# A change to a kernel

A Trainium2 kernel in raw Bass. Each change is traced through the code before it is run; then its result is given, and at the end why.

## The inputs

From the reference program:

~~~python
kernel_name = 'mk_recurrent_d4_jaxref_r8_984bf0'
~~~

The reference program's inputs, by name, type and shape:

~~~text
L0_attn_x: float32 [1, 2048, 128]
L0_attn_Wq: float32 [128, 128]
L0_attn_bq: float32 [128]
L0_attn_Wk: float32 [128, 128]
L0_attn_bk: float32 [128]
L0_attn_Wv: float32 [128, 128]
L0_attn_bv: float32 [128]
L0_attn_Wo: float32 [128, 128]
L0_attn_bo: float32 [128]
L0_ffn_weight: float32 [128, 128]
L0_ffn_aux_weight1: float32 [128, 128]
L0_ffn_aux_weight2: float32 [128, 128]
L0_ffn_bias: float32 [128]
L1_attn_Wq: float32 [128, 128]
L1_attn_bq: float32 [128]
L1_attn_Wk: float32 [128, 128]
L1_attn_bk: float32 [128]
L1_attn_Wv: float32 [128, 128]
L1_attn_bv: float32 [128]
L1_ffn_router_weight: float32 [32, 128]
L1_ffn_e_score_bias: float32 [32]
L1_ffn_gate_up_proj: float32 [32, 128, 128]
L1_ffn_down_proj: float32 [32, 128, 64]
L1_ffn_shared_gate_w: float32 [128, 128]
L1_ffn_shared_up_w: float32 [128, 128]
L1_ffn_shared_down_w: float32 [128, 128]
L2_attn_W_qkv: float32 [384, 128]
L2_attn_b_qkv: float32 [384]
L2_ffn_Wg: float32 [128, 24]
L2_ffn_W1: float32 [24, 128, 512]
L2_ffn_b1: float32 [24, 512]
L2_ffn_W2: float32 [24, 512, 128]
L2_ffn_b2: float32 [24, 128]
L2_ffn_ln_hid_w: float32 [4, 512]
L2_ffn_ln_hid_b: float32 [4, 512]
L2_ffn_ln_out_w: float32 [128]
L2_ffn_ln_out_b: float32 [128]
L3_attn_qw: float32 [128, 128]
L3_attn_kw: float32 [128, 128]
L3_attn_vw: float32 [128, 128]
L3_attn_ow: float32 [128, 128]
L3_ffn_Wr: float32 [128, 8]
L3_ffn_br: float32 [8]
L3_ffn_W1: float32 [8, 128, 512]
L3_ffn_b1: float32 [8, 512]
L3_ffn_W2: float32 [8, 512, 128]
L3_ffn_b2: float32 [8, 128]
~~~

## The kernel

This version passes the check below. Parts that the changes do not touch are left out, as marked.

~~~python
from contextlib import ExitStack
import concourse.bass as bass
import numpy as np
from concourse import mybir
F32, BF16, I32 = mybir.dt.float32, mybir.dt.bfloat16, mybir.dt.int32
ALU, ACT, AX = mybir.AluOpType, mybir.ActivationFunctionType, mybir.AxisListType
T = 2048
D = 128
P = 128
NT = T // P
BLK = 512
NB = T // BLK
TPB = BLK // P
HEADS = 16
HD = D // HEADS
PARTS = 3
PRODUCTS = (3, 3, 1)
STK = sum(PRODUCTS) * HD
HALF = 64
# ... lines 20 to 30 left out
        self.engine, self.sem, self.n = engine, sem, 0
# ... lines 32 to 35 left out
class Stage:
# ... lines 37 to 40 left out
    def __exit__(self, *said):
        done = self.ctx.__exit__(*said)
        self.nc.clear_and_free_semaphores(self.sems)
        self.nc.all_engine_barrier()
        return done
    def sb(self, name, shape, dt=F32):
        return self.ctx.enter_context(self.nc.sbuf_tensor(f"{self.tag}_{name}", list(shape), dt))
    def ps(self, name, shape, dt=F32):
        return self.ctx.enter_context(self.nc.psum_tensor(f"{self.tag}_{name}", list(shape), dt))
    def sem(self, name):
        sem = self.nc.alloc_semaphore(f"{self.tag}_{name}")
# ... lines 52 to 62 left out
def load_constants(nc, K, A):
    with Stage(nc, "load") as S:
# ... lines 65 to 70 left out
        def _(sp):
            for dst, src in first:
                sp.dma_start(dst, src).then_inc(loaded, 16)
            for dst, n in ((K.squares, "squares"), (K.narrow, "narrow")):
                sp.dma_start(dst[:], A[n]).then_inc(K.weights_loaded, 16)
# ... lines 76 to 78 left out
        def _(dve):
# ... lines 80 to 86 left out
            dve.tensor_copy(K.ident_low[:, :], K.ident[HALF:P, :]).then_inc(made, 1)
            dve.tensor_scalar(K.neg_below_low[:, :], masks[HALF:P, 1, :], NEG, None, ALU.mult).then_inc(made, 1)
class Norm:
    def __init__(self, K, S, layer, pT):
        self.K, self.layer, self.pT = K, layer, pT
        self.mv = S.sb("norm_mv", [P, NT, 2])
        self.var, self.rstd, self.tmp = (S.sb(f"norm_{n}", [P, NT]) for n in ("var", "rstd", "tmp"))
        self.order, self.normed, self.turned, self.kept = (
            S.sem(f"norm_{n}") for n in ("order", "normed", "turned", "kept"))
    def act(self, act):
        for c in range(NB):
            act.wait_ge(self.turned, c + 1)
            act.activation(self.K.xnT[:, c * BLK:(c + 1) * BLK], self.pT[:, c % 2, :], ACT.Copy).then_inc(self.kept, 1)
    def dve(self, dve):
        K, mv = self.K, self.mv
# ... lines 102 to 114 left out
    def pe_turn(self, pe, c):
        if c >= 2:
            pe.wait_ge(self.kept, c - 1)
# ... lines 118 to 121 left out
    def pe(self, pe, block):
        for c in range(NB + 1):
            if c < NB:
                self.pe_turn(pe, c)
            if c >= 1:
                pe.wait_ge(self.kept, c)
# ... lines 128 to 131 left out
        self.K = K
# ... lines 133 to 161 left out
        K, E, SH = self.K, L3_E, [P, NT, L3_E]
# ... lines 163 to 211 left out
        if i == 6:
            chain(dve.tensor_tensor(base, base, chosen, ALU.mult))
            chain(dve.reduce_sum(self.slot[:, :], base, AX.X))
            dve.tensor_copy(K.slot3_i[:, :], self.slot[:, :])
        if i == 7:
            SB = [P, L3_TILES, E]
            chain(dve.tensor_tensor(self.behind[:, :, :], K.iota[:, 0:L3_TILES].unsqueeze(2).broadcast_to(SB),
                                    self.end[:, :].unsqueeze(1).broadcast_to(SB), ALU.is_ge))
            chain(dve.reduce_sum(self.expert[:, :], self.behind[:, :, :], AX.X))
            chain(dve.tensor_scalar(self.expert[:, :], self.expert[:, :], float(E - 1), None, ALU.min))
            dve.tensor_copy(K.tile_expert[:, :], self.expert[:, :])
def head_projections(nc, K, layer, wq, wk, wv=None, bq=None, bk=None, rope=None, first=(), loads=()):
    with Stage(nc, f"proj{layer}") as S:
        scale = float(np.float32(HD) ** np.float32(-0.5))
        full = S.sb("full", [P, 4, BLK])
        rest = S.sb("rest", [P, 4, BLK])
        parts = [[S.sb(f"part{w}{a}", [P, T], BF16) for a in range(PARTS)] for w in range(2)]
        pq = S.ps("pq", [P, 4, BLK])
        pv = S.ps("pv", [P, 2, BLK])
        norm = Norm(K, S, layer, pv)
        swp = S.sb("swp", [P, 2, BLK]) if rope else None
        ps_swap = S.ps("ps_swap", [P, 2, BLK]) if rope else None
        scaled = S.sb("scaled", [P, 2, D]) if rope else None
        bias = None if rope else S.sb("bias", [P, 1])
        (projected, vproj, taken, vkept, scaled_q, order, whole, hi, r1, mid, lo) = (
            S.sem(n) for n in ("projected", "vproj", "taken", "vkept", "scaled_q", "order", "whole", "hi", "r1", "mid",
                               "lo"))
        stored = [S.sem(f"stored_{n}") for n in "qk"]
        routing = Top1Routing(nc, K, S, pv[:, 0, :], pv[:, 1, :]) if rope else None
        ones_in = S.sem("ones_in")
        ROUTE_AT, PLACES_AT = (0, 1, 2, 5, 6, 6, 7, 8), 5
        block = S.block()
        N = 2 * NB
# ... lines 245 to 254 stand in the diff
                sp.dma_start(dst, src).then_inc(sem, 16)
            if rope:
                sp.wait_ge(K.rope_loaded, 32)
            for dst, src, sem in loads:
                sp.dma_start(dst, src).then_inc(sem, 16)
            for w in range(2):
                for a, done in enumerate((hi, mid, lo)):
                    sp.wait_ge(done, NB * (w + 1))
# ... lines 263 to 278 stand in the diff
                w, b = divmod(n, NB)
                cols = slice(b * BLK, (b + 1) * BLK)
                if n == 0:
                    pe.wait_ge(K.weights_loaded, WEIGHT_LOADS)
                    if rope:
                        pe.wait_ge(scaled_q, 2)
                if n >= 4:
                    pe.wait_ge(whole, n - 3)
                mm = pe.matmul(pq[:, n % 4, :], w_qk[w], K.xnT[:, cols], start=True, stop=True)
                if rope:
                    if n >= 2:
                        pe.wait_ge(whole, n - 1)
                    mm = pe.matmul(ps_swap[:, n % 2, :], w_swapped[w], K.xnT[:, cols], start=True, stop=True)
                mm.then_inc(projected, 1)
                if rope and n == PLACES_AT:
                    routing.pe_places(pe)
            early = 2 if rope else NB
            norm.pe(pe, lambda b: project(b) if b < early else None)
            if rope:
                routing.pe_logits(pe)
            for n in range(early, N):
                project(n)
            if rope:
                pe.wait_ge(routing.counted, 1)
            for t in range(NT if rope else 0):
                if t % TPB == 0 and t >= 2 * TPB:
                    pe.wait_ge(vkept, t // TPB - 1)
                mm = pe.matmul(pv[:, t // TPB % 2, t % TPB * P:(t % TPB + 1) * P], K.xnT[:, t * P:(t + 1) * P],
                               wv, start=True, stop=True)
                if t % TPB == TPB - 1:
                    mm.then_inc(vproj, 1)
        def v_block(c):
            return K.v[:, c * TPB:(c + 1) * TPB, :], pv[:, c % 2, :].rearrange("p (t d) -> p t d", d=D)
        @block.scalar
        def _(act):
            if rope:
                act.wait_ge(K.weights_loaded, WEIGHT_LOADS)
                for i, w in enumerate((wq, rope[0])):
                    act.mul(scaled[:, i, :], w, scale).then_inc(scaled_q, 1)
            norm.act(act)
            if not rope:
                act.wait_ge(K.weights_loaded, WEIGHT_LOADS)
                act.mul(bias[:, :], bq, scale).then_inc(scaled_q, 1)
                act.wait_ge(scaled_q, 1)
            for n in range(N + 1):
                w, b = divmod(n, NB)
                cols = slice(b * BLK, (b + 1) * BLK)
                if n < N and not rope:
                    act.wait_ge(projected, n + 1)
                    if n >= 4:
                        act.wait_ge(r1, n - 3)
                    act.activation(full[:, n % 4, :], pq[:, n % 4, :], ACT.Identity, bias=(bias[:, :], bk)[w],
                                   scale=scale if w == 0 else 1.0).then_inc(taken, 1)
                if n < N:
                    act.wait_ge(whole, n + 1)
                    act.activation(parts[w][0][:, cols], full[:, n % 4, :], ACT.Copy).then_inc(hi, 1)
                if n >= 1:
                    w, b = divmod(n - 1, NB)
                    act.wait_ge(r1, n)
                    act.activation(parts[w][1][:, b * BLK:(b + 1) * BLK], rest[:, (n - 1) % 4, :], ACT.Copy)\
                       .then_inc(mid, 1)
                if rope and n == ROUTE_AT[1]:
                    routing.act_exp(act)
            if rope:
                for c in range(NB):
# ... lines 344 to 350 stand in the diff
            norm.dve(dve)
            dve.wait_ge(K.weights_loaded, WEIGHT_LOADS)
            if rope:
                dve.wait_ge(K.rope_loaded, 32)
            def turn(n):
                w, b = divmod(n, NB)
                cols = slice(b * BLK, (b + 1) * BLK)
                dve.wait_ge(projected, n + 1)
                chain(dve.tensor_tensor(swp[:, n % 2, :], ps_swap[:, n % 2, :], rope[3][:, cols], ALU.mult))
                if n >= 4:
                    dve.wait_ge(hi, n - 3)
                chain(dve.tensor_tensor(full[:, n % 4, :], pq[:, n % 4, :], rope[2][:, cols], ALU.mult))
                dve.tensor_tensor(full[:, n % 4, :], full[:, n % 4, :], swp[:, n % 2, :], ALU.add).then_inc(whole, 1)
            if rope:
                turn(0)
            for n in range(N + 1):
                if rope and n + 1 < N:
                    turn(n + 1)
                if n < N:
                    w, b = divmod(n, NB)
                    dve.wait_ge(hi, n + 1)
                    if n >= 4:
                        dve.wait_ge(lo, n - 3)
                    dve.tensor_tensor(rest[:, n % 4, :], full[:, n % 4, :], parts[w][0][:, b * BLK:(b + 1) * BLK],
                                      ALU.subtract).then_inc(r1, 1)
                if n >= 1:
                    w, b = divmod(n - 1, NB)
                    cols = slice(b * BLK, (b + 1) * BLK)
                    dve.wait_ge(mid, n)
                    dve.tensor_tensor(parts[w][2][:, cols], rest[:, (n - 1) % 4, :], parts[w][1][:, cols],
                                      ALU.subtract).then_inc(lo, 1)
                if rope:
                    for i, at in enumerate(ROUTE_AT):
                        if at == n:
                            routing.dve_step(dve, i)
def query_loads(K, h):
    yield 0, 2 * PARTS * HD, K.parts[0][h].rearrange("a d t -> (a d) t").unsqueeze(0).broadcast_to([2, PARTS * HD, T])
    yield 2 * PARTS * HD, STK, K.parts[0][h, 0]
def key_loads(K, h):
    for part, n in enumerate(PRODUCTS):
        at = sum(PRODUCTS[:part]) * HD
        yield at, at + n * HD, K.parts[1][h, part].unsqueeze(0).broadcast_to([n, HD, T])
def first_queries(K, causal):
# ... lines 394 to 404 stand in the diff
    runs = []
    if causal:
        units = [[piece(u, b) for b in range(NB)] for u in range(4)]
        units += [[piece(u + 8, 3, True)] + [piece(u, b) for b in (1, 2, 3)] for u in range(4, 8)]
        units += [[piece(u, 3, True), piece(u, 2, True), piece(u + 1, 2), piece(u + 1, 3)] for u in (8, 10)]
    else:
        units = [[piece(u, b) for b in range(NB)] for u in range(NT)]
    for i in range(NT):
        hi = (i + 1) * P if causal else T
        blocks = [(b, min(BLK, hi - b * BLK)) for b in range(NB) if b * BLK < hi]
        each = 1 if causal else 2
        for k in range(0, len(blocks), each):
            runs.append((i, blocks[k:k + each], causal and k + each >= len(blocks)))
    return units, runs
def attention_heads(nc, K, layer, causal, scatter=None, spread=()):
    units, runs = causal_plan(causal)
    NU, ITEMS = len(units), len(runs)
    chunks = [(u, k) + piece for u, pieces in enumerate(units) for k, piece in enumerate(pieces)]
    NC = len(chunks)
    first_chunk = [NB * u for u in range(NU + 2)]
    ROUND = 3
    SLACK = 2
    LEAD = SLACK + (ITEMS * 2 // 5 if causal else ITEMS // 4)
    EVEN = 550
    FILLED, RING, SUMS = (3, 3, 2) if causal else (4, 3, 1)
    before = [sum(len(blocks) for _, blocks, _ in runs[:j]) for j in range(ITEMS + 1)]
    BLOCKS = before[-1]
    load = [EVEN + sum(c1 - c0 for _, _, c0, c1, _ in pieces) for pieces in units]
    upto = [round(ITEMS * sum(load[:u]) / sum(load)) for u in range(NU + 1)]
    TURN_UNIT = min(u for u in range(NU) if upto[u] + LEAD >= ITEMS + SLACK)
    TURN_AT = first_chunk[TURN_UNIT + 1] + RING
    EVENTS = NC + 1
    def ahead(u):
        return [(1, j) if j < ITEMS else (2, j - ITEMS) for j in range(upto[u] + LEAD, upto[u + 1] + LEAD)]
    with Stage(nc, f"heads{layer}") as S:
        qs = [K.first_q] + [S.sb(f"qs{i}", [P, T], BF16) for i in range(1, ROUND)]
        ks = [K.first_k] + [S.sb(f"ks{i}", [P, T], BF16) for i in range(1, ROUND)]
        vh = [S.sb(f"vh{i}", [P, NT, VW]) for i in range(ROUND)]
        ot = [S.sb(f"ot{i}", [P, SUMS, BLK]) for i in range(ROUND)]
        probs = [S.sb(f"probs{i}", [P, T]) for i in range(2)]
        run_max = S.sb("run_max", [P, NT, NB])
        neg_max = S.sb("neg_max", [P, NT])
        left, warm = S.sb("left", [P, NT]), S.sb("warm", [P, 1])
        if causal:
            mask_end, masked_out = S.sb("mask_end", [P, BLK], BF16), S.sb("masked_out", [P, TPB, BLK], BF16)
        max_parts = S.sb("max_parts", [P, P // NT, NT], BF16)
        max_rows = S.sb("max_rows", [PARTS * NT, P], BF16)
        pS = S.ps("pS", [P, RING, BLK])
        pM = S.ps("pM", [P, FILLED, BLK])
        pO = S.ps("pO", [P, SUMS, BLK])
        preset, scored, exped, filled, taken, splitting, split, rows_in, v_in, used, ot_kept, zeroed = (
            S.sem(n) for n in ("preset", "scored", "exped", "filled", "taken", "splitting", "split", "rows_in", "v_in",
                               "used", "ot_kept", "zeroed"))
        v_preset, masked_set = S.sem("v_preset"), S.sem("masked_set")
        feed = None if causal else FirstFeedForward(K, S, pS, probs)
        divide = None if causal else Denominators(K, S, ot[(HEADS - 1) % ROUND][:, 0, :])
        ones_set = [None] + [S.sem(f"ones_set{i}") for i in range(1, ROUND)]
        stacked = [K.first_loaded[causal]] + [S.sem(f"stacked{i}") for i in range(1, ROUND)]
# ... lines 463 to 469 stand in the diff
            for h in range(HEADS):
                one_head(h // ROUND, h % ROUND)
        def exists(p, c):
            return not isinstance(p, int) or ROUND * p + c < HEADS
        def place(p, c, n):
            return n + (1 if n >= TURN_AT and exists(p, c + 1) else 0)
        def load_stacks(p, c):
            h = ROUND * p + c
            for half in (0, HALF):
                for row, end, src in query_loads(K, h):
                    yield qs[c % ROUND][half + row:half + end, :], src, stacked[c % ROUND]
                for row, end, src in key_loads(K, h):
                    yield ks[c % ROUND][half + row:half + end, :], src, stacked[c % ROUND]
        def split_max(queue, g):
            queue.wait_ge(splitting, 4 * g + 1)
            if g > 0:
                queue.wait_ge(rows_in, 16 * PARTS * g)
            queue.tensor_copy(max_parts[:, 0, :], neg_max[:, :]).then_inc(splitting, 1)
            queue.wait_ge(splitting, 4 * g + 2)
            queue.tensor_tensor(left[:, :], neg_max[:, :], max_parts[:, 0, :], ALU.subtract).then_inc(splitting, 1)
            queue.wait_ge(splitting, 4 * g + 3)
            queue.tensor_copy(max_parts[:, 1, :], left[:, :]).then_inc(splitting, 1)
            queue.wait_ge(splitting, 4 * g + 4)
            queue.tensor_tensor(max_parts[:, 2, :], left[:, :], max_parts[:, 1, :], ALU.subtract).then_inc(split, 1)
        def store_sums(queue, h, c, stored):
            for b in range(NB):
                queue.dma_start(K.head_out[h, :, b * BLK:(b + 1) * BLK], ot[c][b * 32:b * 32 + HD + 1, 0, :])\
                     .then_inc(stored, 16)
            for k, b in SECOND:
                queue.dma_start(K.head_more[h, :, (b - 2) * BLK:(b - 1) * BLK], ot[c][k * 32:k * 32 + HD + 1, 1, :])\
                     .then_inc(stored, 16)
        LAST = HEADS - 1
        def store_last(queue, turn):
            queue.wait_ge(ot_kept, LAST + 2)
            kept = ot[LAST % ROUND]
            pieces = [(K.head_out[LAST, :, b * BLK:(b + 1) * BLK], kept[b * 32:b * 32 + HD + 1, 0, :]) for b in range(NB)]
            pieces += [(K.head_more[LAST, :, (b - 2) * BLK:(b - 1) * BLK], kept[k * 32:k * 32 + HD + 1, 1, :])
                       for k, b in SECOND]
            for dst, src in pieces[turn::2]:
                queue.dma_start(dst, src).then_inc(last_stored, 16)
        @block.sync
        def _(sp):
# ... lines 512 to 515 left out
            def one_head(p, c):
                if exists(p, c + 2):
                    for i, (dst, src, sem) in enumerate(load_stacks(p, c + 2)):
                        sp.wait_ge(scored, EVENTS * (ROUND * p + c) + 2 + 2 * i)
                        sp.dma_start(dst, src).then_inc(sem, 16)
# ... lines 521 to 525 left out
                for dst, src, sem in spread[ROUND * p + c:ROUND * p + c + 1]:
                    sp.dma_start(dst, src).then_inc(sem, 16)
            sp.wait_ge(ones_set[1], 1)
            for dst, src, sem in load_stacks(0, 1):
                sp.dma_start(dst, src).then_inc(sem, 16)
# ... lines 531 to 536 left out
            if causal:
# ... lines 538 to 544 left out
        def _(pool):
            def take_v(p, c):
# ... lines 547 to 549 left out
                pool.tensor_copy(vh[c % ROUND][:, :, 0:HD], K.v[:, :, bass.ds(h * HD, HD)]).then_inc(v_in, 1)
            def one_head(p, c):
# ... lines 552 to 559 left out
                if not causal and exists(p, c + 1):
                    split_max(pool, h + 1)
                if feed and h == 1:
                    feed.pool_gate_bias(pool)
                if scatters:
                    pool.wait_ge(used, NU * h + 8)
                    scatter.tile(pool, 2 * h + 1)
                if exists(p, c + 1):
                    pool.wait_ge(ot_kept, h + 2)
                    store_sums(pool, h, c, ot_stored[c])
                if scatter and h == NT // 2:
                    scatter.finish(pool)
            for i in range(1, ROUND):
                pool.memset(ks[i][HALF // 2:HALF, :], 1.0).then_inc(ones_set[i], 1)
                pool.wait_ge(ones_set[i], 1)
            for i in range(ROUND):
                pool.memset(vh[i][:, :, HD:VW], 0.0).then_inc(zeroed, 1)
            pool.wait_ge(zeroed, ROUND)
            for i in range(ROUND):
                pool.memset(vh[i][:, :, HD:HD + 1], 1.0).then_inc(v_preset, 1)
            pool.wait_ge(v_preset, ROUND)
            if feed:
                pool.wait_ge(feed.ffn_kept, feed.STEPS)
            take_v(0, 0)
            if not causal:
                split_max(pool, 0)
            every_head(one_head)
        @block.tensor
        def _(pe):
            def bank_of(c, j, k):
                return (BLOCKS * c + before[j] + k) % FILLED
            def fill(p, c, j):
                n = BLOCKS * (ROUND * p + c) + before[j + 1]
                i, blocks, _ = runs[j]
# ... lines 594 to 599 stand in the diff
                    rows = slice(HALF, HALF + STK)
                    mm = pe.matmul(pM[:, bank_of(c, j, k), 0:w], qs[c % ROUND][rows, i * P:(i + 1) * P],
                                   ks[c % ROUND][rows, b * BLK:b * BLK + w], start=True, stop=True)
                mm.then_inc(filled, 1)
            def turn(p, c, event):
                e, slot = event
                if not isinstance(e, int) or e >= RING:
                    pe.wait_ge(exped, e - RING + 1)
                pe.wait_ge(split, ROUND * p + c + 1)
                pe.transpose(pS[:, slot, :].bitcast(BF16)[:, 0:P], max_parts[:, :, :].rearrange("p a t -> p (a t)"),
                             K.ident_b[:, :]).then_inc(scored, 1)
            def score_chunk(p, c, n):
                h = ROUND * p + c
                _, _, u, _, c0, c1, _ = chunks[n]
                e = EVENTS * h + place(p, c, n) + 1
                slot = (EVENTS * c + place(p, c, n) + 1) % RING
                if n == 0:
                    pe.wait_ge(rows_in, 16 * PARTS * (h + 1))
                if not isinstance(e, int) or e >= RING:
                    pe.wait_ge(exped, e - RING + 1)
                diag = causal and c0 == u * P
                rows, mask = slice(0, STK + PARTS), slice(0, HALF)
                mm = pe.matmul(pS[:, slot, 0:c1 - c0], ks[c % ROUND][rows, u * P:(u + 1) * P],
                               qs[c % ROUND][rows, c0:c1], start=True, stop=not diag)
                if diag:
                    pe.matmul(pS[:, slot, 0:P], K.ident_b[mask, :], K.neg_below[mask, :], start=False, stop=False)
                    mm = pe.matmul(pS[:, slot, 0:P], K.ident_low[:, :], K.neg_below_low[:, :], start=False,
                                   stop=True)
                mm.then_inc(scored, 1)
            def sum_unit(p, c, u):
                h = ROUND * p + c
                if u == 0:
                    pe.wait_ge(v_in, h + 1)
                    pe.wait_ge(ot_kept, h + 1)
                pe.wait_ge(exped, EVENTS * h + place(p, c, first_chunk[u + 1] - 1) + 2)
                for k, (t, b, c0, c1, second) in enumerate(units[u]):
                    group = [n for n, ch in enumerate(chunks) if (ch[1], ch[6]) == (k, second)]
# ... lines 637 to 641 left out
            def one_head(p, c):
                for u in range(NU):
# ... lines 644 to 647 left out
                    if causal:
# ... lines 649 to 651 left out
                    for k in range(len(new) + 1):
                        for (d, j), at in zip(todo, behind):
                            if at == k:
# ... lines 655 to 679 left out
        def _(act):
# ... lines 681 to 688 left out
            def one_head(p, c):
                h = ROUND * p + c
                for n, (u, k, _, b, c0, c1, _) in enumerate(chunks):
                    if not causal and n == RING and h > 0:
# ... lines 693 to 706 left out
            if not causal:
# ... lines 708 to 712 left out
        def _(dve):
            def take(p, c, j):
# ... lines 715 to 717 left out
                at = [(BLOCKS * c + before[j] + k) % FILLED for k in range(len(blocks))]
                if not causal:
                    both = pM[:, at[0]:at[0] + 2, :]
                    dve.reduce_max(run_max[:, i, blocks[0][0] // 2:blocks[0][0] // 2 + 1], both.rearrange("p k c -> p (k c)"),
                                   AX.X).then_inc(taken, 2)
                else:
                    for (b, w), bank in zip(blocks, at):
# ... lines 725 to 737 left out
                if causal:
# ... lines 739 to 741 left out
            def one_head(p, c):
# ... lines 743 to 745 left out
                for u in range(NU):
                    if causal and u == NU - 1:
# ... lines 748 to 753 left out
            if causal:
# ... lines 755 to 772 left out
        self.K, self.ring, self.probs = K, ring, probs
# ... lines 774 to 776 left out
        K, ring = self.K, self.ring.shape[1]
# ... lines 778 to 796 left out
        K, ring = self.K, self.ring.shape[1]
# ... lines 798 to 816 left out
        K = self.K
# ... lines 818 to 824 left out
class Denominators:
    def __init__(self, K, S, last):
        self.K, self.last = K, last
# ... lines 828 to 832 left out
    def sp_others(self, sp):
        K, n, rows = self.K, self.others, slice(0, self.others * HD)
        sp.dma_start(self.packed[rows, :], K.head_out[0:n, HD, :].rearrange("h (c t) -> h c t", c=HD))\
          .then_inc(self.den_in, 16)
        sp.dma_start(K.sums0[rows, :], K.head_out[0:n, 0:HD, :]).then_inc(self.rows_in, 16)
        sp.wait_ge(self.inverted, 1)
        sp.dma_start(K.head_inv[0:n].rearrange("h (c t) -> (h c) t", c=HD), self.packed[rows, :])\
          .then_inc(self.inv_stored, 16)
        sp.wait_ge(self.inv_stored, 16)
        sp.dma_start(K.inv0[rows, :], K.head_inv[0:n].unsqueeze(1).broadcast_to([n, HD, T])).then_inc(self.rows_in, 16)
    def sp_last(self, sp):
        K, rows = self.K, slice(self.others * HD, P)
        for b in range(NB):
            sp.dma_start(K.sums0[rows, b * BLK:(b + 1) * BLK], self.last[b * 32:b * 32 + HD, :])\
# ... lines 847 to 849 left out
    def spread_inverse(self, queue, turn):
        K, rows = self.K, slice(self.others * HD, P)
        queue.wait_ge(self.last_inverted, 1)
        for b in range(turn, NB, 2):
            row = b * 32 + HD
            queue.dma_start(K.inv0[rows, b * BLK:(b + 1) * BLK],
                            self.inv_last[row:row + 1, :].unsqueeze(1).broadcast_to([1, HD, BLK]))\
                 .then_inc(K.last_in[b], 16)
    def dve_others(self, dve):
        rows = slice(0, self.others * HD)
# ... lines 860 to 899 left out
        self.K, self.A = K, A
# ... lines 901 to 934 left out
        K, E = self.K, L1_E
# ... lines 936 to 976 left out
def attention_row_sums(nc, K, A, layer, wq, wk, wv, bq, bk, bv, loads=()):
    scale = float(np.float32(1.0) / np.sqrt(np.float32(D)))
    with Stage(nc, f"rowsum{layer}") as S:
# ... lines 980 to 985 left out
        (projected, kept, vproj, vkept, scored, maxed, exped, order) = (
            S.sem(n) for n in ("projected", "kept", "vproj", "vkept", "scored", "maxed", "exped", "order"))
# ... lines 988 to 991 left out
        def _(sp):
            for dst, src, sem in loads:
                sp.dma_start(dst, src).then_inc(sem, 16)
            routing.store(sp)
        @block.tensor
        def _(pe):
# ... lines 998 to 1004 left out
            pe.wait_ge(kept, NB)
# ... lines 1006 to 1010 left out
            pe.wait_ge(kept, 2 * NB)
            pe.wait_ge(vkept, NB)
            routing.pe_logits(pe, LOGITS)
            for i in range(NT):
# ... lines 1015 to 1018 left out
                hi = (i + 1) * P
                for b in range(-(-hi // BLK)):
                    c0, c1 = b * BLK, min((b + 1) * BLK, hi)
                    diag = c1 == hi
# ... lines 1023 to 1031 left out
        def _(act):
            norm.act(act)
            for n in range(2 * NB):
                w, b = divmod(n, NB)
                act.wait_ge(projected, n + 1)
                act.activation((qT, kT)[w][:, b * BLK:(b + 1) * BLK], pS[w][:, b * BLK:(b + 1) * BLK], ACT.Identity,
                               bias=(bq, bk)[w][:, :]).then_inc(kept, 1)
            for i in range(NT):
                if i == 1:
                    routing.act_exp(act)
                hi = (i + 1) * P
# ... lines 1043 to 1045 left out
                act.activation(probs[:, i % 2, 0:hi], pS[i % 2][:, 0:hi], ACT.Exp, bias=neg[:, i:i + 1], scale=scale,
# ... lines 1047 to 1215 left out
class Attention2:
    def __init__(self, K, S, banks):
        self.K = K
# ... lines 1219 to 1228 left out
        (self.projected, self.kept, self.vproj, self.vkept, self.scored, self.maxed, self.exped, self.turned,
         self.turn_kept, self.summed, self.inverted, self.finished, self.order) = (
            S.sem(n) for n in ("projected", "kept", "vproj", "vkept", "scored", "maxed", "exped", "turned",
                               "turn_kept", "summed", "inverted", "finished", "att_order"))
        self.groups = [i // TPB + 1 for i in ATT_ORDER]
        self.before = [sum(self.groups[:s]) for s in range(NT + 1)]
    def pe_project(self, pe, w, b):
        if w == 1:
            pe.wait_ge(self.kept, b + 1)
# ... lines 1238 to 1248 left out
    def act_project(self, act):
        for n in range(2 * NB):
            w, b = divmod(n, NB)
            act.wait_ge(self.projected, n + 1)
            act.activation((self.qT, self.kT)[w][:, b * BLK:(b + 1) * BLK], self.pS[:, b, :], ACT.Identity,
                           bias=self.b_qk[w]).then_inc(self.kept, 1)
# ... lines 1255 to 1260 left out
    def pe_step(self, pe, s):
        K = self.K
# ... lines 1263 to 1281 left out
        if s == 0:
            pe.wait_ge(self.kept, 2 * NB)
# ... lines 1284 to 1341 left out
def layer2(nc, K, A):
# ... lines 1343 to 1345 left out
    with Stage(nc, "second") as S:
# ... lines 1347 to 1351 left out
        def part(n):
            return work[:, n * NT * E:(n + 1) * NT * E].rearrange("p (t e) -> p t e", e=E)
        raw, shifted, gates, hit, cand, prod, base = (part(n) for n in range(7))
        chosen, kept = [part(7), part(8)], [part(9), part(10)]
# ... lines 1356 to 1400 left out
        def few_at(j):
            at = j % 2 * L2_AT_ONCE
            return few[:, at:at + L2_AT_ONCE, :]
        X_AT = [0, 1, 2, 3, 4, 5, 6, 7, 4, 5, 6, 7]
        def x_rows_at(j):
            at, rows = X_AT[j], slice(X_AT[j] % 4 * L2_AT_ONCE, (X_AT[j] % 4 + 1) * L2_AT_ONCE)
            if at < 4:
                return K.g[0:R, rows, :]
            return few_at(at) if at < 6 else K.s[0:R, (at - 6) * L2_AT_ONCE:(at - 5) * L2_AT_ONCE, :]
        @block.sync
        def _(sp):
# ... lines 1412 to 1417 left out
            for k, n in enumerate(("L2_ffn_ln_out_w", "L2_ffn_ln_out_b")):
                sp.dma_start(ln_out[:, k, :], A[n].unsqueeze(0).partition_broadcast(P)).then_inc(ln_out_in, 16)
            def load_norm(c):
                for k, n in enumerate(("L2_ffn_ln_hid_w", "L2_ffn_ln_hid_b")):
# ... lines 1422 to 1471 left out
        def _(pe):
# ... lines 1473 to 1482 left out
            for c in range(2):
                pe.wait_ge(picked, c + 1)
                for t in range(NT):
# ... lines 1486 to 1491 left out
                    for n, (o, j) in enumerate(adds):
# ... lines 1493 to 1497 left out
            def turn_x(j):
# ... lines 1499 to 1501 left out
                for at in range(L2_AT_ONCE):
                    mm = pe.transpose(pX[:, at, :], x_rows_at(j)[:, at, :], K.ident[0:R, 0:R])
                mm.then_inc(x_turned, 1)
            def open_tile(n):
                e = n % E
                j, at = divmod(n, L2_AT_ONCE)
                if at == 0:
# ... lines 1509 to 1516 left out
                pe.matmul(pY[0:R, n % 2, :], xT[:, j % 2, at, :], w[:, e, :], start=True, stop=False)
# ... lines 1518 to 1520 left out
            for n in range(L2_TILES):
                open_tile(n)
                j, at = divmod(n, L2_AT_ONCE)
                if at == 1 and j + 1 < 2 * L2_LOADS:
                    turn_x(j + 1)
                if n - E in ATT_BEHIND:
                    pe.wait_ge(xT_kept, min(j + (2 if at >= 1 else 1), 2 * L2_LOADS))
# ... lines 1528 to 1554 left out
            for half in (range(E), range(E, L2_TILES)):
                turn_hid(half[0])
                for n in half:
                    if n + 1 in half:
# ... lines 1559 to 1563 left out
        def _(act):
# ... lines 1565 to 1576 left out
            for n in range(L2_TILES):
# ... lines 1578 to 1581 left out
                j, at = divmod(n, L2_AT_ONCE)
                if at == 1 and j + 1 < 2 * L2_LOADS:
# ... lines 1584 to 1596 left out
            def keep_y(n):
                j, at = divmod(n, L2_AT_ONCE)
# ... lines 1599 to 1601 left out
                if at == 0 and j >= 2:
                    act.wait_ge(y_stored[j % 2], 16 * (j // 2))
                act.activation(few_at(j)[:, at, :], pY[0:R, n % 2, 0:D], ACT.Copy).then_inc(y_kept, 1)
# ... lines 1605 to 1608 left out
            for half in (range(E), range(E, L2_TILES)):
                keep_hT(half[0])
                for n in half:
                    if n + 1 in half:
# ... lines 1613 to 1623 left out
        def _(dve):
# ... lines 1625 to 1644 left out
            for c in range(2):
                dve.wait_ge(located, c + 1)
                chain(dve.scalar_tensor_tensor(kept[c], loc[c], float(L2_CAP), chosen[c], ALU.is_lt, ALU.mult))
                chain(dve.tensor_tensor(prod, gates, kept[c], ALU.mult))
                chain(dve.reduce_sum(weight[:, c, :], prod, AX.X))
                chain(dve.tensor_tensor(prod, loc[c], base, ALU.add))
                chain(dve.tensor_tensor(prod, prod, kept[c], ALU.mult))
                chain(dve.reduce_sum(slot[:, c, :], prod, AX.X))
                chain(dve.reduce_sum(held[:, c, :], kept[c], AX.X))
# ... lines 1654 to 1767 left out
        def _(pool):
# ... lines 1769 to 1776 left out
            def gather(c):
                for t in range(TPB * c, TPB * (c + 1)):
                    if t >= TPB:
                        pool.wait_ge(taken, t - TPB + 1)
                    for k, dst in enumerate((got0[t], got1[t])):
                        pool.indirect_dma_start(
                            out=dst, out_offset=None, in_=K.h_slots[c // 2],
# ... lines 1784 to 1830 left out
class Top1Scatter:
    def __init__(self, nc, K):
        self.K, self.scattered = K, nc.alloc_semaphore("scattered3")
        self.listed = nc.alloc_semaphore("listed3")
    def tile(self, pool, t):
        K = self.K
# ... lines 1837 to 1853 left out
        K = self.K
# ... lines 1855 to 1858 left out
def experts_top1(nc, K, out):
    RING, rows, rows_in = L3_RING, K.rows3, K.rows3_in
    with Stage(nc, "experts3") as S:
# ... lines 1862 to 1868 left out
        turned, turn_kept, w1_kept, opened_a, opened_b, rectified_a, rectified_b, closed, kept = (
            S.sem(n) for n in ("turned", "turn_kept", "w1_kept", "opened_a", "opened_b", "rectified_a", "rectified_b",
                               "closed", "kept"))
# ... lines 1872 to 1881 left out
        LAST = L3_TILES - 1
# ... lines 1883 to 1898 left out
        def _(pool):
            for half in range(2):
                pool.dma_start(packed[half * P // 2:(half + 1) * P // 2, :],
                               K.head_out[:, HD, half * T // 2:(half + 1) * T // 2].rearrange("h (c t) -> h c t", c=HD // 2))\
                    .then_inc(den_in, 16)
            pool.dma_start(packed_more[P // 2:P, :], K.head_more[:, HD, :].rearrange("h (c t) -> h c t", c=HD // 2))\
                .then_inc(den_in, 16)
            pool.dma_start(sums[:, :], K.head_out[:, 0:HD, :]).then_inc(sums_in, 16)
            pool.dma_start(sums_more[:, :], K.head_more[:, 0:HD, :]).then_inc(sums_in, 16)
            pool.wait_ge(inverted, 1)
            for half in range(2):
                pool.dma_start(K.head_inv[:, half * T // 2:(half + 1) * T // 2].rearrange("h (c t) -> h c t", c=HD // 2),
                               packed[half * P // 2:(half + 1) * P // 2, :]).then_inc(inv_stored, 16)
            pool.wait_ge(inv_stored, 32)
            pool.dma_start(den[:, :], K.head_inv.unsqueeze(1).broadcast_to([HEADS, HD, T])).then_inc(inv_in, 16)
            for k in range(L3_TILES):
                pool.wait_ge(kept, k + 1)
# ... lines 1916 to 1921 left out
        def _(pe):
# ... lines 1923 to 1927 left out
            def open_tile(k):
# ... lines 1929 to 1931 left out
                for f in range(L3_F):
                    bank, done, free = (pA, opened_a, rectified_a) if f < 2 else (pB, opened_b, rectified_b)
# ... lines 1934 to 1937 left out
                    if f % 2 == 1:
                        mm.then_inc(done, 1)
            def close_tile(k):
                e, n = expert(pe, k), k % 2
                if k >= 2:
                    pe.wait_ge(kept, k - 1)
# ... lines 1944 to 2004 left out
        def _(dve):
# ... lines 2006 to 2024 left out
            def keep_result(k):
                e = expert(dve, k)
                dve.wait_ge(closed, k + 1)
                dve.tensor_tensor(outs[:, k, :], pY[:, k % 2, 0:D], K.b2_3[:, bass.ds(e, 1), :], ALU.add)\
                   .then_inc(kept, 1)
# ... lines 2030 to 2064 left out
def recurrent_layers(nc, A, out):
    with ExitStack() as ctx:
        def sb(name, shape, dt=F32):
            return ctx.enter_context(nc.sbuf_tensor(f"k_{name}", list(shape), dt))
        def dram(name, shape, dt=F32):
            return nc.dram_tensor(f"k_{name}_dram", tuple(shape), dt, kind="Internal").ap()
        K = Kept()
        K.x, K.xn, K.s, K.g, K.v = (sb(n, [P, NT, D]) for n in ("x", "xn", "s", "g", "v"))
        K.xnT = sb("xnT", [D, T])
        K.ident = sb("ident", [P, P])
        K.ident_b, K.above_b, K.ones_b, K.neg_above, K.neg_below = (
            sb(n, [P, P], BF16) for n in ("ident_b", "above_b", "ones_b", "neg_above", "neg_below"))
        K.ident_low, K.neg_below_low = (sb(n, [HALF, P], BF16) for n in ("ident_low", "neg_below_low"))
        K.squares = sb("squares", [D, len(SQUARES), D])
        K.w = {n: K.squares[:, i, :] for i, n in enumerate(SQUARES)}
        K.narrow = sb("narrow", [P, sum(NARROW.values())])
        K.col, at = {}, 0
        for n, width in NARROW.items():
            K.col[n] = K.narrow[:, at:at + width]
            at += width
        K.iota, K.floor, K.after = K.col["c_iota"], K.col["c_floor"], K.col["c_after"]
        K.wr1, K.wg2, K.wr3 = K.col["wr1"], K.col["wg2"], K.col["wr3"]
        K.sgate1, K.sup1, K.sdown1 = K.w["sgate1"], K.w["sup1"], K.w["sdown1"]
        K.rows_of = sb("rows_of", [P, sum(ROWS.values())])
        K.row, at = {}, 0
        for n, width in ROWS.items():
            K.row[n] = K.rows_of[:, at:at + width]
            at += width
        K.stats = sb("stats", [P, NT, 6])
        K.coef = sb("coef", [P, 2, NT])
        K.slot_i, K.place_i = sb("slot_i", [P, 2, NT], I32), sb("place_i", [P, 2, NT], I32)
        K.parts = [dram(f"parts{w}", (HEADS, PARTS, HD, T), BF16) for w in range(2)]
        K.head_out = dram("head_out", (HEADS, HD + 1, T))
        slots_x, slots_hid = ([dram(f"{n}{k}", ((L2_SLOTS + T) * w,)) for k in range(2)]
                              for n, w in (("x_slots", D), ("hid_slots", L2_H)))
        K.x_slots, K.hid_slots = ([a.rearrange("(n d) -> n d", d=w) for a in slots]
                                  for slots, w in ((slots_x, D), (slots_hid, L2_H)))
        K.h_slots, K.y_slots = ([dram(f"{n}{k}", (L2_SLOTS, w)) for k in range(2)]
                                for n, w in (("h_slots", L2_H), ("y_slots", D)))
        slots_x3 = dram("x3_slots", (L3_TILES * P * D,))
        K.x3_slots, K.y_tokens = slots_x3.rearrange("(n d) -> n d", d=D), dram("y_tokens", (T + L3_TILES * P, D))
        K.token_of, K.token_ids = dram("token_of", (L3_TILES * P, 1), I32), sb("token_ids", [P, NT], I32)
        K.rows3_in = [nc.alloc_semaphore(f"rows3_in{n}") for n in range(L3_GROUPS)]
        K.slot_token = sb("slot_token", [P, L3_TILES], I32)
        K.head_more = dram("head_more", (HEADS, HD + 1, T // 2))
        K.head_inv = dram("head_inv", (HEADS, T))
        K.last_in = [nc.alloc_semaphore(f"last_in{b}") for b in range(NB)]
        K.sums0, K.inv0 = K.xnT, K.s[:, :, :].rearrange("p t d -> p (t d)")
        K.to_clear = [a[0:n * w].rearrange("(p c) -> p c", p=P) for a, n, w in (
            *((a, L2_SLOTS, D) for a in slots_x), *((a, L2_SLOTS, L2_H) for a in slots_hid),
            (slots_x3, L3_TILES * P, D))]
        K.slot3_i, K.gate = sb("slot3_i", [P, NT], I32), sb("gate", [P, NT])
        K.tile_expert = sb("tile_expert", [P, L3_TILES], I32)
        K.weights_loaded, K.l1_loaded, K.rope_loaded, K.l3_loaded, K.cleared = (
            nc.alloc_semaphore(n) for n in ("weights_loaded", "l1_loaded", "rope_loaded", "l3_loaded", "cleared"))
        K.clears = 16 * (2 + sum(-(-a.shape[1] // CLEAR) for a in K.to_clear))
        with ExitStack() as layer1:
            def sb1(name, shape, dt=F32):
                return layer1.enter_context(nc.sbuf_tensor(f"k_{name}", list(shape), dt))
            K.zeros = sb1("zeros", [P, CLEAR])
            K.comb1, K.comb_stored = dram("comb1", (L1_E, T)), nc.alloc_semaphore("comb_stored")
            K.row_den, K.row_zero, K.row_inv, K.row_weight = (
                sb1(n, [P, NT]) for n in ("row_den", "row_zero", "row_inv", "row_weight"))
# ... lines 2128 to 2134 stand in the diff
            clears = [(a[:, c:min(c + CLEAR, a.shape[1])], K.zeros[:, 0:min(CLEAR, a.shape[1] - c)], K.cleared)
                      for a in K.to_clear for c in range(0, a.shape[1], CLEAR)]
            clears += [(K.token_of, A["c_spare3"], K.cleared), (K.token_ids[:, :], A["c_ids"], K.cleared)]
            attention_heads(nc, K, 0, causal=False, spread=clears)
            first0.close()
            finish_layer0(nc, K)
            loads = [(dst[:], A[n], K.l1_loaded) for dst, n in ((K.gate1, "gate1"), (K.up1, "up1"), (K.down1, "down1"))]
            attention_row_sums(nc, K, A, 1, K.w["L1_attn_Wq"], K.w["L1_attn_Wk"], K.w["L1_attn_Wv"], K.col["L1_attn_bq"],
                               K.col["L1_attn_bk"], K.row["L1_attn_bv"], loads)
            ffn_top6(nc, K)
        layer2(nc, K, A)
        K.w1_3, K.w2_3 = sb("w1_3", [D, L3_E, L3_H + L3_F]), sb("w2_3", [P, L3_E, L3_F, D])
        K.b2_3, K.rows3 = sb("b2_3", [P, L3_E, D]), sb("rows3", [P, L3_TILES, D])
        with ExitStack() as first3:
            K.first_q, K.first_k = (first3.enter_context(nc.sbuf_tensor(f"heads3_{n}_first", [P, T], BF16)) for n in "qk")
            with ExitStack() as rotary:
                K.cos, K.sin = (rotary.enter_context(nc.sbuf_tensor(f"k_{n}", [D, T], F32)) for n in ("cos", "sin"))
                head_projections(nc, K, 3, K.w["L3_attn_qw"], K.w["L3_attn_kw"], K.w["L3_attn_vw"],
                                 rope=(K.w["L3_qw_swapped"], K.w["L3_kw_swapped"], K.cos, K.sin),
                                 first=[(K.cos[:], A["c_cos"], K.rope_loaded), (K.sin[:], A["c_sin"], K.rope_loaded)],
                                 loads=[(dst[:], src, K.l3_loaded) for dst, src in (
                                     (K.w1_3, A["w1_3"]), (K.w2_3, A["w2_3"]),
                                     (K.b2_3, A["L3_ffn_b2"].partition_broadcast(P)))])
            attention_heads(nc, K, 3, causal=True, scatter=Top1Scatter(nc, K))
        experts_top1(nc, K, out)
def constants():
    i, tok = np.arange(P), np.arange(NT)[None, :] * P + np.arange(P)[:, None]
    masks = np.stack([i[None, :] > i[:, None], i[None, :] < i[:, None], np.ones((P, P), bool)], axis=1)
    c = {"c_ident": np.eye(P), "c_masks": masks, "c_iota": np.broadcast_to(np.arange(L1_E), (P, L1_E)),
         "c_floor": np.where(tok == T - 1, LOWEST, 0.0), "c_after": T - 1 - tok}
    group = np.arange(NT) // (NT // L2_GROUPS)
    c["c_base2"] = np.broadcast_to(L2_HALF * np.arange(L2_E) + L2_PITCH * (group % 2)[:, None], (P, NT, L2_E))
    c["c_spare2"] = L2_SLOTS + T // 2 * np.arange(2)[None, :, None] + (tok % (T // 2))[:, None, :]
    f32 = np.float32
    freq = np.arange(T, dtype=f32)[None, :] * (f32(1) / f32(10000) ** (np.arange(0, HD, 2, dtype=f32) / f32(HD)))[:, None]
    sign = np.where(np.arange(HD) % 2 == 0, -1, 1)[:, None]
# ... lines 2171 to 2175 left out
def layouts(I):
# ... lines 2177 to 2185 left out
    for n, m in enumerate("qkv"):
# ... lines 2187 to 2219 left out
~~~

## The check

Each version is built for the chip and then run in the instruction-level simulator with its race detector on. The run must end, and the outputs must be finite and agree with the reference within bounds. A version can fail by a data race, a semaphore race, a deadlock, NaN or inf, wrong values, a read of memory that it has not written, or a refusal by the build. The simulator fills memory that was never written with NaN and refuses most reads of bytes that still belong to an earlier tile.

## Change 1, to the kernel above

~~~diff
--- before.py
+++ after.py
@@ -245,10 +245,13 @@
         whole = whole if rope else taken
         w_qk = (scaled[:, 0, :] if rope else wq, wk)
         w_swapped = (scaled[:, 1, :], rope[1]) if rope else None
-        def load_first_queries(queue):
+        def load_first_queries(queue, landed):
             queue.wait_ge(stored[0], 16 * PARTS)
             for dst, src in first_queries(K, bool(rope)):
-                queue.dma_start(dst, src).then_inc(K.first_loaded[bool(rope)], 16)
+                queue.dma_start(dst, src).then_inc(landed[bool(rope)], 16)
+        def load_first_keys(queue, landed, part, half):
+            for dst, src in first_keys(K, parts[1][part], part, half):
+                queue.dma_start(dst, src).then_inc(landed[bool(rope)], 16)
         @block.sync
         def _(sp):
             for dst, src, sem in first:
@@ -263,16 +266,21 @@
                     if w == 1:
                         if a == 0:
                             sp.wait_ge(ones_in, 1)
-                        for dst, src in first_keys(K, parts[1][a], a):
-                            sp.dma_start(dst, src).then_inc(K.first_loaded[bool(rope)], 16)
-                    sp.dma_start(K.parts[w][:, a, :, :], parts[w][a][:, :]).then_inc(stored[w], 16)
-                    if rope and (w, a) == (1, 0):
-                        load_first_queries(sp)
+                        load_first_keys(sp, K.first_loaded, a, 0)
+                    if w == 0 or rope:
+                        sp.dma_start(K.parts[w][:, a, :, :], parts[w][a][:, :]).then_inc(stored[w], 16)
             for w in range(2):
                 sp.wait_ge(stored[w], 16 * PARTS)
+            sp.wait_ge(K.first_loaded[bool(rope)], 16 * (sum(PRODUCTS) + (0 if rope else 4)))
         @block.gpsimd
         def _(pool):
             pool.memset(K.first_k[HALF // 2:HALF, :], 1.0).then_inc(ones_in, 1)
+            for a, done in enumerate((hi, mid, lo)):
+                pool.wait_ge(done, 2 * NB)
+                load_first_keys(pool, K.first_by_pool, a, HALF)
+                if rope and a == 0:
+                    load_first_queries(pool, K.first_by_pool)
+            pool.wait_ge(K.first_by_pool[bool(rope)], 16 * (sum(PRODUCTS) + (4 if rope else 0)))
         @block.tensor
         def _(pe):
             def project(n):
@@ -344,7 +352,10 @@
                     act.wait_ge(vproj, c + 1)
                     act.activation(*v_block(c), ACT.Copy).then_inc(vkept, 1)
             else:
-                load_first_queries(act)
+                for a, done in enumerate((hi, mid, lo)):
+                    act.wait_ge(done, 2 * NB)
+                    act.dma_start(K.parts[1][:, a, :, :], parts[1][a][:, :]).then_inc(stored[1], 16)
+                load_first_queries(act, K.first_loaded)
         @block.vector
         def _(dve):
             chain = Chain(dve, order)
@@ -394,11 +405,10 @@
     for half in (0, HALF):
         for row, end, src in query_loads(K, 0):
             yield K.first_q[half + row:half + end, :], src
-def first_keys(K, kept, part):
+def first_keys(K, kept, part, half):
     n, at = PRODUCTS[part], sum(PRODUCTS[:part]) * HD
-    for half in (0, HALF):
-        for k in range(n):
-            yield K.first_k[half + at + k * HD:half + at + (k + 1) * HD, :], kept[0:HD, :]
+    for k in range(n):
+        yield K.first_k[half + at + k * HD:half + at + (k + 1) * HD, :], kept[0:HD, :]
 def causal_plan(causal):
     def piece(u, b, second=False):
         return u, b, max(b * BLK, u * P if causal else 0), (b + 1) * BLK, second
@@ -463,7 +473,8 @@
         ot_stored = [S.sem(f"ot_stored{i}") for i in range(ROUND)]
         last_stored = S.sem("last_stored")
         block = S.block()
-        LOADS, FIRST_LOADS = 10, 4 + 2 * sum(PRODUCTS)
+        LOADS, FIRST_KEYS, FIRST_QUERIES = 10, sum(PRODUCTS), 4
+        FIRST_LOADS = FIRST_KEYS + (0 if causal else FIRST_QUERIES)
         SECOND = sorted({(k, b) for _, k, _, b, _, _, second in chunks if second})
         STORES = NB + len(SECOND)
         def every_head(one_head):
@@ -594,6 +605,8 @@
                 if j == 0:
                     loads = LOADS * (p + c // ROUND + 1) + (FIRST_LOADS - LOADS if c % ROUND == 0 else 0)
                     pe.wait_ge(stacked[c % ROUND], 16 * loads)
+                    if (p, c) == (0, 0):
+                        pe.wait_ge(K.first_by_pool[causal], 16 * (FIRST_KEYS + (FIRST_QUERIES if causal else 0)))
                 if not isinstance(n, int) or n > FILLED:
                     pe.wait_ge(taken, n - FILLED)
                 for k, (b, w) in enumerate(blocks):
@@ -2128,7 +2141,8 @@
             K.gate1, K.up1, K.down1 = sb1("gate1", [D, L1_E * L1_I]), sb1("up1", [D, L1_E * L1_I]), sb1(
                 "down1", [P, L1_J, D])
             first0 = layer1.enter_context(ExitStack())
-            K.first_loaded = [nc.alloc_semaphore(f"first_loaded{i}") for i in range(2)]
+            K.first_loaded, K.first_by_pool = ([nc.alloc_semaphore(f"{n}{i}") for i in range(2)]
+                                               for n in ("first_loaded", "first_by_pool"))
             K.first_q, K.first_k = (first0.enter_context(nc.sbuf_tensor(f"heads0_{n}_first", [P, T], BF16)) for n in "qk")
             load_constants(nc, K, A)
             head_projections(nc, K, 0, K.w["L0_attn_Wq"], K.w["L0_attn_Wk"], bq=K.col["L0_attn_bq"], bk=K.col["L0_attn_bk"])
~~~

### Trace

1. The hunks in order.
 - Hunk 1: `load_first_queries` takes the semaphore list `landed`. A new `load_first_keys(queue, landed, part, half)` issues one half of the key rows.
 - Hunk 2: SP loads only half 0 of `K.first_k`, and stores `K.parts[1]` only when `rope` is set. It gains a final wait on `K.first_loaded`. Pool gains waits on `hi`, `mid` and `lo`, the half-64 key loads, the queries in the rope case, and a final wait on `K.first_by_pool`.
 - Hunk 3: ACT, without rope, stores `K.parts[1]` on `stored[1]` and then loads the queries.
 - Hunk 4: `first_keys` takes `half`.
 - Hunk 5: `FIRST_LOADS` becomes 7 plus 0 or 4.
 - Hunk 6: PE gains a wait on `K.first_by_pool[causal]` at the first fill.
 - Hunk 7: two more semaphores are allocated.

2. Counts of the key loads. `PRODUCTS = (3, 3, 1)`, so `first_keys` yields 3, 3 and 1 copies for parts 0, 1 and 2: seven DMAs per half. With `HD` = 8, part 0 writes rows half+0..23, part 1 half+24..47 and part 2 half+48..55. SP covers rows 0..55 and Pool rows 64..119. The old loop wrote both ranges from SP, so no row is lost and none is written twice.

3. Counts of the query loads. `first_queries` runs two halves and `query_loads` yields two entries, giving four DMAs: rows 0..47 and 48..55, then 64..111 and 112..119. All four go through one queue in each case, ACT in layer 0 and Pool in layer 3.

4. Semaphore totals.
 - Layer 0 (`rope` None, index 0): `first_loaded[0]` gets 7 from SP and 4 from ACT, 11*16 = 176. SP waits for `16 * (7 + 4)` = 176. `first_by_pool[0]` gets 7*16 = 112, and Pool waits for 112.
 - Layer 3 (index 1): `first_loaded[1]` gets 112 and SP waits for 112. `first_by_pool[1]` gets 7 + 4 = 11, which is 176, and Pool waits for 176.
 - In `attention_heads`, `FIRST_LOADS` is 11 for layer 0 and 7 for layer 3. The new PE wait is 112 for layer 0 and 176 for layer 3. All four agree.

5. Is the later arithmetic on `stacked[0]` still right? `load_stacks` yields (2 + 3) * 2 = 10 DMAs per head, equal to `LOADS`. For p = 0, c = 0, `loads` = 10 + (11 - 10) = 11 in layer 0, or 10 + (7 - 10) = 7 in layer 3. For head 3 (p = 1, c = 0) it is 21 or 17, which is the first count plus 10. For head 15 (p = 5, c = 0) it is 61 or 57, the first count plus five heads of ten. When c arrives as 3, `c // ROUND` adds the same round. The count closes at each trip.

6. Can several increments meet one of these waits? `first_loaded[0]` is fed by two queues, but the waits on it in this stage ask for the full 176, so neither order of arrival matters. The Trainium skill's DMA page states that only the full increment means all data landed, and that two DMAs in flight sharing a semaphore make an intermediate count ambiguous. No intermediate count of `first_loaded`, `first_by_pool` or `stored` is waited on: the `stored` waits are all 48 of 48.

7. Does anyone still wait for a `stored[1]` that nobody raises? In layer 0 SP skips the w = 1 store, and ACT issues `act.dma_start(K.parts[1][:, a, :, :], ...)` three times: 48. SP's closing loop waits `stored[1]` for 48. With rope, SP issues all three itself. The next stage's `load_stacks(0, 1)` on SP reads `K.parts[1]` in DRAM only after that wait, so the DRAM read is ordered behind the writes.

8. Are the sources complete when read? With `N = 2 * NB` = 8, ACT raises `hi` once for each n = 0..7, and `mid` once for each n = 1..8. DVE raises `lo` once for n = 1..8. Each ends at 8 = `2 * NB`. Pool and ACT wait for 8 before reading `parts[1][a]`, which covers blocks 4..7 of w = 1. For `hi` and `mid` ACT waits on its own earlier instructions, which is the completion wait that a DMA reading an ACT result needs. `lo` comes from DVE and depends on `mid` reaching 8, already issued before ACT leaves its loop.

9. Is there a cycle? SP's last waits in layer 0 need ACT's stores and queries. ACT's queries need `stored[0]` at 48, issued by SP in its w = 0 pass, before any w = 1 wait. That pass needs `lo` at 4, from DVE, which waits on `mid` and `hi` from ACT's loop, and ACT enters its new waits only after that loop. SP's w = 1 pass needs `ones_in`, raised by Pool's first instruction. In layer 3 Pool needs `hi` at 8, then `stored[0]` at 48, again raised by SP's w = 0 pass. No printed wait depends on a later Pool instruction in this stage. The chain has a start and no loop.

10. Does Pool's memset collide with its new loads? `pool.memset(K.first_k[HALF // 2:HALF, :], 1.0)` writes rows 32..63. SP's keys write rows 24..55 partly on top, and SP still waits `ones_in` before a = 0, with a = 1 and 2 later on the same sequencer. Pool's rows begin at 64, so no row is shared. Rows 56..58 keep 1.0 for the maximum rows.

11. Are the new Pool and ACT DMAs legal? They are bf16 to bf16 copies, SBUF to SBUF or between SBUF and DRAM, with no cast, transpose or PSUM side. The key source is `kept[0:HD, :]` and the destination eight partitions. The query source is a DRAM broadcast, and the DMA page allows a source to repeat. Each row is 4096 bytes contiguous, so descriptors are few: 128 rows for the longest.

12. Can `parts` be released while a DMA still reads it? `parts` and the stage semaphores end with `Stage`. SP waits for all of its key copies and every store, and in layer 0 also ACT's queries. Pool waits for its own copies. Every DMA of this stage that reads `parts`, or raises `stored`, is therefore awaited by some engine before the stage closes. Removal of the old `load_first_queries(sp)` drops only a wait on `stored[0]`, which SP repeats at the end.

13. Does PE read first-head rows before they land? `fill` reads rows 64..119 in its printed matmul, and `score_chunk` rows 0..58. At j = 0 with (p, c) = (0, 0), PE waits `stacked[0]` and then `first_by_pool`, ahead of the matmul. Later score matmuls follow on the same in-order queue. The refill of `ks[0]` by head 3 comes after waits on `scored`, hence after these reads. The call sites of `fill` are left out, but the closing waits of step 12 already put these bytes in place before the next stage.

14. Names and lifetime. `parts`, `hi`, `mid`, `lo` and `PRODUCTS` are all in scope where used. The generator in hunk 7 unpacks into two lists of two. `first_by_pool` is allocated outside any `Stage`, so it is not cleared before PE waits on it; indices 0 and 1 keep layers 0 and 3 apart. Two more semaphores are used; the total cannot be formed, as allocations are left out.

15. Weighing. No printed count, order or lifetime fails. The riskiest new access is Pool's write of `K.first_k` rows 64..119 from `parts[1]`, read later by PE on another engine. `pe.wait_ge(K.first_by_pool[causal], ...)` closes the read, and Pool's final wait closes the release of the source. What remains uncertain is the semaphore total and the left-out lines. The forecast is a pass.

Verdict before the run: it passes the check (chance of passing: 88 in 100).

### Result

The version passed the check.

## Why change 1 passed

A near version failed with a data race:

~~~text
RaceCondition: Single-core race (core 0)
WRITE(heads0_probs0) without proper synchronization with prior op READ(proj0_part10) that updates first_loaded0 to 48, but this WRITE only waited on first_loaded0 >= 0. The prior op is SDMA packets on HWDGE queue of SP (qSPDynamicHW) engines 0,1,2,3,4,5,6,7 (#11 on engine 0).
Prior Instruction I-109 :  SP DMACopy out=[dt.bfloat16@heads0_k_first_set+32768:[[2048, 8], [1, 2048]]] in=[dt.bfloat16@proj0_part10_set:[[2048, 8], [1, 2048]]] queue=qSPDynamicHW mode=Copy oob_is_err=True cce_op=AluOpType.bypass single_packet=False ant_dge_precooked=False  update:S[first_loaded0]+=16
[cut]
~~~

From that version to this one:

~~~diff
--- before.py
+++ after.py
@@ -272,4 +272,5 @@
             for w in range(2):
                 sp.wait_ge(stored[w], 16 * PARTS)
+            sp.wait_ge(K.first_loaded[bool(rope)], 16 * (sum(PRODUCTS) + (0 if rope else 4)))
         @block.gpsimd
         def _(pool):
@@ -280,4 +281,5 @@
                 if rope and a == 0:
                     load_first_queries(pool, K.first_by_pool)
+            pool.wait_ge(K.first_by_pool[bool(rope)], 16 * (sum(PRODUCTS) + (4 if rope else 0)))
         @block.tensor
         def _(pe):
~~~

The place most likely to break is the end of the projection stage. `parts` comes from `S.sb`, so its bytes are released when `Stage` exits, while SP DMAs into `K.first_k` can still read it as their source. The next stage allocates `probs` and other buffers there.

The near version lacks exactly two lines, the closing waits on `K.first_loaded` and `K.first_by_pool`. Its message names that pair: a WRITE of `heads0_probs0` against an SP `DMACopy` reading `proj0_part10`, with the write having "only waited on first_loaded0 >= 0". That copy is a key load (source `parts[1][0]`, eight partitions), the one that brings `first_loaded0` to 48.

In the passing version SP waits for 16 * (7 + 4) = 176 on `first_loaded0` and Pool for 16 * 7 = 112 on `first_by_pool0`. In layer 3 these are 112 and 176. Each equals everything raised, so every copy has read its source before that engine leaves the block, and `Stage.__exit__` puts `all_engine_barrier()` before the next stage.

PE's wait inside `fill` guards the arrival of the first keys and queries, not the reuse of `parts`. The rule is the DMA page's: only the full increment shows a DMA has finished. The message shows the checker applies it to source reads too.

On a chip. No chip run of this version is shown, and a pass in the simulator leaves that open.

The trace in hindsight. Step 12 decided it: it asked whether `parts` could be released under a DMA and closed on the two added waits, with the totals from step 4 (176 and 112, then 112 and 176), which recount correctly.

Step 13's rows 0..58 for `score_chunk` hold: `STK` is 7 * 8 = 56 and `PARTS` is 3, so `slice(0, STK + PARTS)` is rows 0..58, which is right. Steps 13 and 14 leaned on left-out lines, the calls of `fill` and the other semaphore allocations. The result settles both doubts for the simulator and the build.

To carry over. When DMAs are moved to another queue and their source is a buffer of the stage, check that the full count of each queue's semaphore is waited for before a later stage writes those bytes; a wait by the later consumer protects the source only if that write comes behind it.
